# A change to a kernel

A Trainium2 kernel in raw Bass. Each change is traced through the code before it is run; then its result is given, and at the end why.

## The inputs

From the reference program:

~~~python
kernel_name = 'mk_xattn_ffn_d1_seqx_r4_842b16'
~~~

The reference program's inputs, by name, type and shape:

~~~text
x: float32 [8, 512, 256]
ctx_1024: float32 [8, 512, 256]
L0_xattn_wq: float32 [256, 256]
L0_xattn_bq: float32 [256]
L0_xattn_wk: float32 [256, 256]
L0_xattn_bk: float32 [256]
L0_xattn_wv: float32 [256, 256]
L0_xattn_bv: float32 [256]
L0_xattn_wo: float32 [256, 256]
L0_xattn_bo: float32 [256]
L0_ffn_Wg: float32 [256, 8]
L0_ffn_bg: float32 [8]
L0_ffn_W1: float32 [8, 256, 512]
L0_ffn_b1: float32 [8, 512]
L0_ffn_W2: float32 [8, 512, 256]
L0_ffn_b2: float32 [8, 256]
~~~

## The kernel

This version passes the check below. Parts that the changes do not touch are left out, as marked.

~~~python
from contextlib import ExitStack
import concourse.bass as bass
import concourse.mybir as mybir
from concourse.alu_op_type import AluOpType as ALU
ACT = mybir.ActivationFunctionType
AX = mybir.AxisListType
F32 = mybir.dt.float32
F32R = mybir.dt.float32r
BF16 = mybir.dt.bfloat16
I32 = mybir.dt.int32
P = 128
B, S, D = 8, 512, 256
H, DH = 16, 16
NT = S // P
DC = D // P
HPG = 4
NG = H // HPG
HPF = P // DH
EPS = 1e-5
SCALE = DH ** -0.5
HALF = 64
PARTS = 3
ROW_M = 3 * DH
SLOTS = NT * HPG
PREP = {(0, 0): "CT0", (0, 2): "CT1", (0, 12): "K0", (0, 14): "XT0", (1, 0): "XT1", (1, 2): "Q0",
        (2, 0): "V0", (2, 2): "V1", (2, 8): "K1", (2, 10): "Q1"}
POST = {(0, 8): "AT0", (0, 10): "AT1", (1, 9): "OP0", (1, 12): "OP1",
        (2, 12): "XG0", (2, 14): "XG1", (3, 0): "LG", (3, 9): "PX"}
EACH = {4: "MT", 6: "OT"}
LN = {(0, 0): "stats0", (0, 2): "stats1", (0, 4): "sums", (0, 8): "apply0", (0, 10): "apply1", (0, 12): "bias"}
LN2 = {(1, 13): "stats0", (1, 15): "stats1", (2, 1): "sums", (2, 6): "apply0", (2, 8): "apply1"}
ROUTE_EXP, ROUTE_TOP, ROUTE_GATES = (3, 2), (3, 4), (3, 7)
E, TOPK, HID = 8, 2, 512
HC = HID // P
TEMP, GATE_EPS = 5.0, 1e-9
TOKENS = B * S
CAP = TOKENS + P
ROWS = E * CAP + P
GATE0, TOKEN, ROW_W = D, D + E, D + E + 1
NO_TOKEN = 1 << 20
TILES = -(-(TOKENS * TOPK // P + E - 1) // 8) * 8
RING = 4
AHEAD = 8
def settle(eng, passed):
    eng.sem_inc(passed, 1)
class Chain:
    def __init__(self, eng, sem, length, n):
        self.eng, self.sem, self.length, self.base, self.k = eng, sem, length, length * n, 0
    def link(self, instruction):
        self.k += 1
        instruction.then_inc(self.sem, 1)
        self.eng.wait_ge(self.sem, self.base + self.k)
    def end(self):
        assert self.k == self.length, (self.k, self.length)
def schedule(g, s, prep, post, first):
    out = []
    if EACH.get(s) == "MT" and (prep or g < NG - 1):
        out.append("MT")
    if EACH.get(s) == "OT" and not (first and g == 0):
        out.append("OT")
    if prep and (g, s) in PREP:
        out.append(PREP[g, s])
    if post and (g, s) in POST:
        out.append(POST[g, s])
    return out
def build(nc, x, ctx_kv, wqT, bq, wkT, bk, wvT, bv, woT, bo, wg, bg, w1, b1, w2, b2, out):
    with ExitStack() as stack:
        def sb(name, shape, dt=F32):
            return stack.enter_context(nc.sbuf_tensor(name, shape, dt))
        def sem(name):
            return stack.enter_context(nc.semaphore(name))
        with ExitStack() as unsplit:
            x_all = unsplit.enter_context(nc.sbuf_tensor("x_all", [P, B * NT, D], F32))
            w1_sb = unsplit.enter_context(nc.sbuf_tensor("w1_sb", [P, E, DC, HID], F32))
# ... lines 75 to 78 left out
        before = sb("before", [P, P], BF16)
# ... lines 80 to 85 left out
        pad = sb("pad", [P, ROW_W])
# ... lines 87 to 129 left out
        with ExitStack() as attention:
            def att(name, shape, dt=F32):
                return attention.enter_context(nc.sbuf_tensor(name, shape, dt))
# ... lines 133 to 160 left out
        b2_sb = sb("b2_sb", [P, E, D])
# ... lines 162 to 180 left out
        ps_max = [stack.enter_context(nc.psum_tensor(f"ps_max{n}", [P, 2, S], F32)) for n in range(2)]
        ps_st = [stack.enter_context(nc.psum_tensor(f"ps_st{n}", [P, S], F32)) for n in range(2)]
        ps_pv = stack.enter_context(nc.psum_tensor("ps_pv", [P, S], F32))
        ps_x = stack.enter_context(nc.psum_tensor("ps_x", [P, S], F32))
# ... lines 185 to 187 left out
        q_dram = nc.dram_tensor("q_dram", (B, 2, PARTS * DH, 2, 2, 2, S), F32).ap()
        k_dram = nc.dram_tensor("k_dram", (B, 2, PARTS * DH, 2, 2, 2, S), F32).ap()
        xs_dram = nc.dram_tensor("xs_dram", (ROWS, ROW_W), F32).ap()
# ... lines 191 to 193 left out
        names = ["XT0", "XT1", "CT0", "CT1", "Q0", "K0", "Q1", "K1", "V0", "V1", "MT", "OT",
                 "AT0", "AT1", "OP0", "OP1", "XG0", "XG1", "LG", "PX", "CN"]
        full = {n: sem(f"full_{n}") for n in names}
        done = {n: sem(f"done_{n}") for n in names}
        weights_in = sem("weights_in")
        x0_in, x_in, kv_in = sem("x0_in"), sem("x_in"), sem("kv_in")
        ones_set, ident_set, bq_scaled = sem("ones_set"), sem("ident_set"), sem("bq_scaled")
        ones_in = sem("ones_in")
        max_full, max_free = sem("max_full"), sem("max_free")
        st_full, exp_done = sem("st_full"), sem("exp_done")
        pv_done, o_out = sem("pv_done"), sem("o_out")
        split_done = sem("split_done")
        stored = sem("stored")
        stack_in = [sem(f"stack_in{g}") for g in range(NG)]
        m_in = [sem(f"m_in{g}") for g in range(NG)]
        v_in = sem("v_in")
        stats_done, rstd_done, xn_done = sem("stats_done"), sem("rstd_done"), sem("xn_done")
        ln_chain, ot_chain, pool_chain = sem("ln_chain"), sem("ot_chain"), sem("pool_chain")
        bo_added = sem("bo_added")
        out_done = sem("out_done")
        pool_const = sem("pool_const")
        passed_dve, passed_pool, passed_sp = sem("passed_dve"), sem("passed_pool"), sem("passed_sp")
        ln2_chain, ln2_stats, rstd2_done, xg_done = sem("ln2_chain"), sem("ln2_stats"), sem("rstd2_done"), sem("xg_done")
        ga_chain, gb_chain, gg_chain = sem("ga_chain"), sem("gb_chain"), sem("gg_chain")
        gc_chain, tab_chain = sem("gc_chain"), sem("tab_chain")
# ... lines 219 to 223 left out
        w1_in, w2_in, b12_in = sem("w1_in"), sem("w2_in"), sem("b12_in")
# ... lines 225 to 228 left out
        f_h, f_h_out, f_gelu = sem("f_h"), sem("f_h_out"), sem("f_gelu")
        f_ht, f_ht_hi, f_ht_out = sem("f_ht"), sem("f_ht_hi"), sem("f_ht_out")
        f_y, f_y_out, f_scaled = sem("f_y"), sem("f_y_out"), sem("f_scaled")
        f_added = [sem(f"f_added{k}") for k in range(RING)]
        block = stack.enter_context(nc.Block())
        @block.sync
        def _(sp):
            def load_kv(b):
                if not (isinstance(b, int) and b == 0):
                    sp.wait_ge(full["CT1"], b)
                sp.dma_start(kv[:], kv_tiles[:, bass.ds(b * NT, NT), :]).then_inc(kv_in, 16)
            def load_stack(b, g, first=False):
                sp.wait_ge(stored, 2 * 16 * PARTS * (2 * b + g // 2 + 1))
                if not first:
                    sp.wait_ge(st_full, SLOTS * (NG * (b - 1) + g) + SLOTS)
                    sp.wait_ge(max_full, (SLOTS // 2) * (NG * (b - 1) + g) + SLOTS // 2)
                settle(sp, passed_sp)
                for h in range(2):
                    for dst, src in ((q_st, q_dram), (k_st, k_dram)):
                        sp.dma_start(dst[HALF * h:HALF * h + ROW_M, 2 * g:2 * g + 2, :].bitcast(F32),
                                     src[bass.ds(b, 1), g // 2, :, g % 2, :, h, :].rearrange("o d r s -> (o d) r s")
                                     ).then_inc(stack_in[g], 16)
                    sp.dma_start(q_st[HALF * h + ROW_M:HALF * h + ROW_M + 1, 2 * g:2 * g + 2, :].bitcast(F32).rearrange("o r (c d) -> o (r c) d", d=D),
                                 pad[0:1, 0:D].unsqueeze(1).to_broadcast([1, 2 * S // D, D])).then_inc(stack_in[g], 16)
            def store_parts(b, f):
                sp.wait_ge(split_done, 4 * (2 * b + f + 1))
                settle(sp, passed_sp)
                for n, (dram, order) in enumerate(((q_dram, (qk_hi, qk_hi, qk_lo)), (k_dram, (qk_hi, qk_lo, qk_hi)))):
                    for part, src in enumerate(order):
                        sp.dma_start(dram[bass.ds(b, 1), f, part * DH:(part + 1) * DH].rearrange("o d g r h s -> (o d g r h) s"),
                                     src[:, n, :].bitcast(F32)).then_inc(stored, 16)
            def put_max(v_b, g):
                sp.wait_ge(done["MT"], NG * v_b + g + 1)
                for j in range(HPG):
                    row = HALF * (j % 2) + ROW_M
                    sp.dma_start(q_st[row:row + 1, 2 * g + j // 2, :].bitcast(F32),
                                 mT[j:j + 1, g % 2, :].bitcast(F32)).then_inc(m_in[g], 16)
            def store_out(b):
                sp.wait_ge(done["OP0"], b + 1)
                sp.wait_ge(done["OP1"], b + 1)
                sp.dma_start(out_tiles[:, bass.ds(b * NT, NT), :],
                             x_all[:, bass.ds(b * NT, NT), :]).then_inc(out_done, 16)
            def load_w2(e, last=False):
                sp.wait_ge(out_done, 16 * (e + 1))
                sp.wait_ge(xg_done, NT * (e + 1))
                sp.dma_start(x_all[:, bass.ds(e * NT, NT), :],
                             w2[bass.ds(e, 1)].rearrange("o (c p) d -> p (o c) d", p=P)).then_inc(w2_last if last else w2_in, 16)
            def body(i, prep, post, first=False):
                if prep:
                    load_kv(i + 1)
                if not first:
                    load_stack(i, 3)
                put_max(i, 1)
                put_max(i, 2)
                if prep:
                    store_parts(i + 1, 0)
                    load_stack(i + 1, 0)
                    load_stack(i + 1, 1)
                put_max(i, 3)
                if post:
                    store_out(i - 1)
                if prep:
                    store_parts(i + 1, 1)
                    load_stack(i + 1, 2)
                    put_max(i + 1, 0)
                if post:
                    load_w2(i - 1)
            sp.dma_start(x_all[:, 0:NT, :], x_tiles[:, 0:NT, :]).then_inc(x0_in, 16)
            load_kv(0)
            for dst, src in ((wq_sb, wqT), (wk_sb, wkT), (wv_sb, wvT), (wo_sb, woT)):
                sp.dma_start(dst[:], src.rearrange("(c p) n -> p c n", p=P)).then_inc(weights_in, 16)
            sp.dma_start(wg_sb[:], wg.rearrange("(c p) e -> p c e", p=P)).then_inc(weights_in, 16)
            sp.dma_start(bg_sb[:], bg.partition_broadcast(P)).then_inc(weights_in, 16)
            for dst, src in ((bq_sb, bq), (bk_sb, bk)):
                sp.dma_start(dst[:], src.rearrange("(c p) -> p c", p=P), allow_slow_non_contiguous=True).then_inc(weights_in, 16)
            for dst, src in ((bv_sb, bv), (bo_sb, bo)):
                sp.dma_start(dst[:], src.partition_broadcast(P)).then_inc(weights_in, 16)
            sp.wait_ge(ones_set, 4)
            for h in range(2):
                row = HALF * h + ROW_M
                sp.dma_start(k_st[row:row + 1, :, :].bitcast(F32), ones_row[:].unsqueeze(1).to_broadcast([1, H // 2, S])).then_inc(ones_in, 16)
            sp.dma_start(x_all[:, NT:, :], x_tiles[:, NT:, :]).then_inc(x_in, 16)
            sp.dma_start(w1_sb[:], w1.rearrange("e (c p) h -> p e c h", p=P)).then_inc(w1_in, 16)
            sp.wait_ge(pool_const, 12)
            sp.dma_start(xs_dram[E * CAP:, :], pad[:]).then_inc(dummy_in, 16)
            store_parts(0, 0)
            load_stack(0, 0, True)
            load_stack(0, 1, True)
            store_parts(0, 1)
            load_stack(0, 2, True)
            load_stack(0, 3, True)
            put_max(0, 0)
            body(0, True, False, True)
            body(1, True, True)
            with sp.Fori(2, B - 1) as i:
                body(i, True, True)
            sp.wait_ge(full["V1"], B)
            sp.wait_ge(stored, 2 * 16 * PARTS * 2 * B)
            sp.dma_start(b1_sb[:], b1.rearrange("e h -> (e h)").partition_broadcast(P).rearrange("p (e h) -> p e h", e=E)).then_inc(b12_in, 16)
            sp.dma_start(b2_sb[:], b2.rearrange("e h -> (e h)").partition_broadcast(P).rearrange("p (e h) -> p e h", e=E)).then_inc(b12_in, 16)
            body(B - 1, False, True)
            store_out(B - 1)
            load_w2(B - 1, last=True)
            sp.wait_ge(tab_done, 1)
            sp.wait_ge(dummy_in, 16)
            sp.wait_ge(scattered, 16 * TOPK * NT * B)
            sp.wait_ge(padded, 16 * E)
            def load_rows(j0, q=0, first=False):
                for k in range(AHEAD):
                    j = j0 + k
                    if not first:
                        sp.wait_ge(f_added[k % RING], 16 * (AHEAD // RING * (q - 1) + k // RING + 1))
                    row = sp.value_load(row_tab[0:1, bass.ds(j, 1)], min_val=0, max_val=ROWS - P)
                    sp.dma_start(xs[:, k, :], xs_dram[bass.ds(row, P), :]).then_inc(xs_in[k], 16)
# ... lines 343 to 346 left out
        def _(pool):
            nc.gpsimd.memset(ones_row[:], 1.0).then_inc(ones_set, 1)
            nc.gpsimd.memset(pad[:], 0.0).then_inc(ones_set, 1)
            for st in (q_st, k_st):
                nc.gpsimd.memset(st[:].bitcast(F32), 0.0).then_inc(ones_set, 1)
# ... lines 352 to 373 left out
            nc.gpsimd.tensor_scalar(region[:], region[:], 8.0, None, ALU.mult).then_inc(pool_const, 1)
            nc.gpsimd.memset(pad[:, TOKEN:TOKEN + 1].bitcast(I32), NO_TOKEN).then_inc(pool_const, 1)
            def ln2(b):
                pool.wait_ge(ln2_stats, b + 1)
                nc.gpsimd.tensor_tensor(rstd2[:], veps2[:], mhalf[:], ALU.pow).then_inc(rstd2_done, 1)
            def scatter(b):
                pool.wait_ge(rows_done, b + 1)
                settle(pool, passed_pool)
                for k in range(TOPK):
                    for t in range(NT):
                        pool.indirect_dma_start(out=xs_dram, out_offset=bass.IndirectOffsetOnAxis(ap=rows[:, k, t:t + 1], axis=0),
                                                in_=xg[:, t, :], in_offset=None).then_inc(scattered, 16)
            def ln(b):
                pool.wait_ge(stats_done, b + 1)
                nc.gpsimd.tensor_tensor(rstd[:], veps[:], mhalf[:], ALU.pow).then_inc(rstd_done, 1)
            def split(b, n, f):
                k = 2 * b + f
                pool.wait_ge(done[("Q", "K")[n] + str(f)], b + 1)
                if not (isinstance(b, int) and b == 0 and f == 0):
                    pool.wait_ge(stored, 2 * 16 * PARTS * k)
                settle(pool, passed_pool)
                nc.gpsimd.tensor_copy(qk_hi[:, n, :], qk32[:, n, :]).then_inc(split_done, 1)
                pool.wait_ge(split_done, 4 * k + 2 * (1 - n) + 1)
                nc.gpsimd.tensor_tensor(qk_lo[:, n, :], qk32[:, n, :], qk_hi[:, n, :].bitcast(F32),
                                        ALU.subtract).then_inc(split_done, 1)
            def place_v(b, g):
                if g == 0:
                    pool.wait_ge(done["V1"], b + 1)
                if not (isinstance(b, int) and b == 0):
                    pool.wait_ge(pv_done, NT * (NG * (b - 1) + g) + NT)
                settle(pool, passed_pool)
                nc.gpsimd.tensor_copy(
                    v_aug[:, :, HPG * g:HPG * (g + 1), 0:DH],
                    v_flat[:, :, P // 2 * g:P // 2 * (g + 1)].rearrange("p t (h d) -> p t h d", d=DH)).then_inc(v_in, 1)
            def body(i, prep, post, first=False):
                if prep:
                    ln(i + 1)
                if not first:
                    place_v(i, 3)
                if prep:
                    split(i + 1, 1, 0)
                    split(i + 1, 0, 0)
                if post:
                    ln2(i - 1)
                if prep:
                    place_v(i + 1, 0)
                    place_v(i + 1, 1)
                    split(i + 1, 1, 1)
                    split(i + 1, 0, 1)
                    place_v(i + 1, 2)
                if post:
                    scatter(i - 1)
            ln(0)
            for f in range(2):
                for n in (1, 0):
                    split(0, n, f)
            for g in range(NG):
                place_v(0, g)
            body(0, True, False, True)
            body(1, True, True)
            with pool.Fori(2, B - 1) as i:
                body(i, True, True)
            body(B - 1, False, True)
            ln2(B - 1)
            scatter(B - 1)
            pool.wait_ge(pad_rows_done, 1)
            for e in range(E):
                pool.indirect_dma_start(out=xs_dram, out_offset=bass.IndirectOffsetOnAxis(ap=pad_rows[:, e:e + 1], axis=0),
                                        in_=pad[:], in_offset=None).then_inc(padded, 16)
            pool.wait_ge(out_done, 16 * B)
            token_bound = pool.to_reg(TOKENS - 1)
# ... lines 445 to 466 left out
        def _(act):
# ... lines 468 to 470 left out
            def misc(name, b, u, g):
                kind, n = name[:2], name[2:]
                if kind == "XT" or kind == "CT":
                    act.wait_ge(full[name], b + 1)
                    if not (isinstance(b, int) and b == 0):
                        act.wait_ge(full["Q1" if kind == "XT" else "V1"], b)
                    dst = (xnT if kind == "XT" else kvT)[:, int(n), :]
                    nc.scalar.copy(dst, ps_x[:]).then_inc(done[name], 1)
                elif name[0] in "QK":
                    f = int(name[1])
                    act.wait_ge(full[name], b + 1)
                    if not (isinstance(b, int) and b == 0 and f == 0):
                        act.wait_ge(split_done, 4 * (2 * b + f))
                    if name[0] == "Q":
                        nc.scalar.activation(qk32[:, 0, :], ps_x[:], ACT.Identity, bias=bq_sb[:, f:f + 1],
                                             scale=SCALE).then_inc(done[name], 1)
                    else:
                        nc.scalar.activation(qk32[:, 1, :], ps_x[:], ACT.Identity,
                                             bias=bk_sb[:, f:f + 1]).then_inc(done[name], 1)
                elif name == "MT":
                    v = u + 1
                    vg = (g + 1) % NG
                    act.wait_ge(full["MT"], v + 1)
                    if not (isinstance(v, int) and v < 2):
                        vb = b if g >= 1 else b - 1
                        act.wait_ge(m_in[(vg - 2) % NG], 64 * (vb + 1))
                    nc.scalar.copy(mT[:, vg % 2, :], ps_x[0:HPG, :]).then_inc(done["MT"], 1)
                elif kind == "XG":
                    act.wait_ge(full[name], b + 1)
                    if not (isinstance(b, int) and b == 0):
                        act.wait_ge(full["LG"], b)
                    nc.scalar.copy(xgT[:, int(n), :], ps_x[:]).then_inc(done[name], 1)
                elif kind == "AT":
                    act.wait_ge(full[name], b + 1)
                    if not (isinstance(b, int) and b == 0):
                        act.wait_ge(full["OP1"], b)
                    nc.scalar.copy(attnT[:, int(n), :], ps_x[:]).then_inc(done[name], 1)
            def route_exp(b):
                act.wait_ge(exp_in, b + 1)
                nc.scalar.activation(ex[:], ld[:], ACT.Exp, scale=1.0 / TEMP).then_inc(exp_out, 1)
            def take_o(u):
                act.wait_ge(pv_done, NT * (u + 1))
                if not (isinstance(u, int) and u == 0):
                    act.wait_ge(full["OT"], u)
                nc.scalar.copy(oT[:], ps_pv[:]).then_inc(o_out, 1)
            def body(i, prep, post, first=False):
                for g in range(NG):
                    u = NG * i + g
                    for s in range(SLOTS):
                        kt, j = divmod(s, HPG)
                        act.wait_ge(st_full, SLOTS * u + s + 1)
                        if j == 0 and not (first and g == 0):
                            act.wait_ge(pv_done, NT * (u - 1) + kt + 1)
                        nc.scalar.activation(probs[:, kt, j, :], ps_st[s % 2][:], ACT.Exp).then_inc(exp_done, 1)
                        if s == 3 and not (first and g == 0):
                            take_o(u - 1)
                        if post and (g, s) == ROUTE_EXP:
                            route_exp(i - 1)
                        for name in schedule(g, s, prep, post, first):
                            if name == "MT":
                                misc(name, i, u, g)
                            elif name in PREP.values():
                                misc(name, i + 1, u, g)
                            elif name in POST.values():
                                misc(name, i - 1, u, g)
# ... lines 536 to 546 left out
            def high_w1(e):
                nc.scalar.copy(w1_hi[:, e], w1_sb[:, e]).then_inc(w_hi_done, 1)
            def high_w2(e):
                nc.scalar.copy(w2_hi[:, e], x_all[:, e * NT:(e + 1) * NT, :]).then_inc(w_hi_done, 1)
# ... lines 551 to 565 left out
            def high_xt(j, k, two):
                act.wait_ge(f_xt, j + 1)
                if two:
                    act.wait_ge(f_h, j - 1)
                nc.scalar.copy(xsT_hi[:, k % 2], ps_xt[k % 2][:, 0:DC * P].rearrange("p (c t) -> p c t", t=P)).then_inc(f_xt_hi, 1)
            def high_ht(j, k, two):
                act.wait_ge(f_ht, j + 1)
                if two:
                    act.wait_ge(f_y, j - 1)
                nc.scalar.copy(hT_hi[:, k % 2], ps_ht[k % 2].rearrange("p (c t) -> p c t", t=P)).then_inc(f_ht_hi, 1)
            def gelu(j, k, two):
                act.wait_ge(f_h_out, j + 1)
                if two:
                    act.wait_ge(f_ht, j - 1)
                nc.scalar.activation(h_act[:, k % 2, :], h_pre[:, k % 2, :], ACT.Gelu).then_inc(f_gelu, 1)
            def experts(j0, first=False, last=False):
                for k in range(AHEAD):
                    j = j0 + k
                    if not (last and k >= AHEAD - 2):
                        high_xt(j + 2, k, True)
                    high_ht(j, k, not (first and k < 2))
                    if not (last and k == AHEAD - 1):
                        gelu(j + 1, k + 1, not (first and k < 1))
# ... lines 589 to 596 left out
        def _(dve):
            def reduce_max(v, g, pair):
                dve.wait_ge(max_full, (SLOTS // 2) * v + pair + 1)
                if pair == 0 and not (isinstance(v, int) and v < 2):
                    dve.wait_ge(full["MT"], v - 1)
                nc.vector.tensor_reduce(negm[:, g % 2, pair // 2, 2 * (pair % 2):2 * (pair % 2) + 2],
                                        ps_max[pair % 2][:], AX.X, ALU.max, negate=True).then_inc(max_free, 1)
            def x_tile(b, t):
                return x_all[:, bass.ds(b * NT + t, 1), :].rearrange("p o d -> p (o d)")
            def ln(part, b):
                if part[:5] == "stats":
                    n = int(part[5])
                    if n == 0:
                        if isinstance(b, int) and b == 0:
                            dve.wait_ge(x0_in, 16)
                        else:
                            dve.wait_ge(x_in, 16)
                    for t in (2 * n, 2 * n + 1):
                        last = nc.vector.bn_stats(stats[:, t, :], x_tile(b, t))
                    last.then_inc(ln_chain, 1)
                elif part == "sums":
                    dve.wait_ge(ln_chain, 3 * b + 2)
                    settle(dve, passed_dve)
                    for t in range(NT):
                        last = nc.vector.bn_aggr(mv[:, t, :], stats[:, t, :])
                    last.then_inc(ln_chain, 1)
                    dve.wait_ge(ln_chain, 3 * b + 3)
                    nc.vector.tensor_scalar(veps[:], mv[:, :, 1], EPS, None, ALU.add).then_inc(stats_done, 1)
                elif part[:5] == "apply":
                    n = int(part[5])
                    if n == 0:
                        dve.wait_ge(rstd_done, b + 1)
                        if not (isinstance(b, int) and b == 0):
                            dve.wait_ge(full["XT1"], b)
                    for t in (2 * n, 2 * n + 1):
                        nc.vector.tensor_scalar(xn[:, t, :], x_tile(b, t), mv[:, t, 0:1], rstd[:, t:t + 1],
                                                ALU.subtract, ALU.mult).then_inc(xn_done, 1)
                else:
                    add_bo(b)
            def add_bo(b):
                dve.wait_ge(xn_done, NT * (b + 1))
                xs = x_all[:, bass.ds(b * NT, NT), :]
                nc.vector.tensor_tensor(xs, xs, bo_sb[:].unsqueeze(1).to_broadcast([P, NT, D]), ALU.add).then_inc(bo_added, 1)
            def misc(name, b, g):
                if name[0] == "V":
                    n = int(name[1])
                    dve.wait_ge(full[name], b + 1)
                    if not (isinstance(b, int) and b == 0):
                        dve.wait_ge(v_in, NG * b)
                    nc.vector.tensor_tensor(v_flat[:, 2 * n:2 * n + 2, :],
                                            ps_x[:].rearrange("p (t d) -> p t d", d=D),
                                            bv_sb[:].unsqueeze(1).to_broadcast([P, 2, D]), ALU.add).then_inc(done[name], 1)
                elif name == "OT":
                    n = NG * b + g
                    dve.wait_ge(full["OT"], n + 1)
                    if g == 0 and not (isinstance(b, int) and b == 0):
                        dve.wait_ge(full["AT1"], b)
                    o = ps_x[:].rearrange("p (t h e) -> p t h e", t=NT, h=HPG)
                    c = Chain(dve, ot_chain, 1, n)
                    c.link(nc.vector.reciprocal(rden[:].rearrange("p (t h) -> p t h", h=HPG), o[:, :, :, DH]))
                    c.end()
                    nc.vector.tensor_tensor(
                        attn[:, :, HPG * DH * g:HPG * DH * (g + 1)].rearrange("p t (h d) -> p t h d", d=DH),
                        o[:, :, :, 0:DH],
                        rden[:].rearrange("p (t h) -> p t h", h=HPG).unsqueeze(3).to_broadcast([P, NT, HPG, DH]),
                        ALU.mult).then_inc(done["OT"], 1)
                elif name == "LG":
                    route_logits(b)
                elif name == "PX":
                    route_rows(b)
                elif name[:2] == "OP":
                    n = int(name[2])
                    dve.wait_ge(full[name], b + 1)
                    dve.wait_ge(bo_added, b + 1)
                    xs = x_all[:, bass.ds(b * NT + 2 * n, 2), :]
                    nc.vector.tensor_tensor(xs, xs, ps_x[:].rearrange("p (t d) -> p t d", d=D), ALU.add).then_inc(done[name], 1)
            def ln2(part, b):
                if part[:5] == "stats":
                    n = int(part[5])
                    dve.wait_ge(done["OP0" if n == 0 else "OP1"], b + 1)
                    settle(dve, passed_dve)
                    for t in (2 * n, 2 * n + 1):
                        last = nc.vector.bn_stats(stats2[:, t, :], x_tile(b, t))
                    last.then_inc(ln2_chain, 1)
                elif part == "sums":
                    dve.wait_ge(ln2_chain, 3 * b + 2)
                    settle(dve, passed_dve)
                    for t in range(NT):
                        last = nc.vector.bn_aggr(mv2[:, t, :], stats2[:, t, :])
                    last.then_inc(ln2_chain, 1)
                    dve.wait_ge(ln2_chain, 3 * b + 3)
                    nc.vector.tensor_scalar(veps2[:], mv2[:, :, 1], EPS, None, ALU.add).then_inc(ln2_stats, 1)
                else:
                    n = int(part[5])
                    if n == 0:
                        dve.wait_ge(rstd2_done, b + 1)
                        if not (isinstance(b, int) and b == 0):
                            dve.wait_ge(scattered, 16 * TOPK * NT * b)
                            dve.wait_ge(full["XG1"], b)
                            dve.wait_ge(token_chain, 2 * b)
                        else:
                            dve.wait_ge(pool_const, 12)
                        nc.vector.tensor_copy(xg[:, :, TOKEN].bitcast(I32), token[:]).then_inc(token_chain, 1)
                    for t in (2 * n, 2 * n + 1):
                        nc.vector.tensor_scalar(xg[:, t, 0:D], x_tile(b, t), mv2[:, t, 0:1], rstd2[:, t:t + 1],
                                                ALU.subtract, ALU.mult).then_inc(xg_done, 1)
                    if n == 1:
                        dve.wait_ge(token_chain, 2 * b + 1)
                        nc.vector.tensor_scalar(token[:], token[:], float(S), None, ALU.add).then_inc(token_chain, 1)
            def over(ap):
                return ap.unsqueeze(2).to_broadcast([P, NT, E])
            def over_tiles(ap):
                return ap.unsqueeze(1).to_broadcast([P, NT, E])
            def route_logits(b):
                if not (isinstance(b, int) and b == 0):
                    dve.wait_ge(exp_out, b)
                dve.wait_ge(full["LG"], b + 1)
                nc.vector.tensor_tensor(lg[:], ps_x[:, 0:NT * E].rearrange("p (t e) -> p t e", e=E), over_tiles(bg_sb[:]),
                                        ALU.add).then_inc(done["LG"], 1)
                dve.wait_ge(done["LG"], b + 1)
                c = Chain(dve, ga_chain, 1, b)
                c.link(nc.vector.tensor_reduce(lmax[:], lg[:], AX.X, ALU.max))
                c.end()
                nc.vector.tensor_tensor(ld[:], lg[:], over(lmax[:]), ALU.subtract).then_inc(exp_in, 1)
# ... lines 721 to 739 left out
            def route_gates(b):
                v = nc.vector
                c = Chain(dve, gg_chain, 2, b)
                c.link(v.scalar_tensor_tensor(gsum[:], top[0][:], GATE_EPS, top[1][:], ALU.add, ALU.add))
                c.link(v.reciprocal(grec[:], gsum[:]))
                dve.wait_ge(chosen_done, b + 1)
                v.tensor_tensor(gated[:], pr[:], chosen[:], ALU.mult).then_inc(gated_done, 1)
                dve.wait_ge(gated_done, b + 1)
                v.tensor_tensor(xg[:, :, GATE0:GATE0 + E], gated[:], over(grec[:]), ALU.mult).then_inc(gates_done, 1)
                c.end()
            def route_rows(b):
# ... lines 751 to 753 left out
                v.tensor_tensor(row_of[:], ps_x[:, 0:NT * E].rearrange("p (t e) -> p t e", e=E), over_tiles(region[:]),
                                ALU.add).then_inc(done["PX"], 1)
                dve.wait_ge(done["PX"], b + 1)
                c = Chain(dve, gc_chain, 6, b)
                for k in range(TOPK):
# ... lines 759 to 764 left out
                dve.sem_inc(rows_done, 1)
            def body(i, prep, post, first=False):
                for g in range(NG):
                    u = NG * i + g
                    for s in range(SLOTS):
                        if s % 2 and (prep or g < 2):
                            reduce_max(u + 2, (g + 2) % NG, s // 2)
                        if prep and (g, s) in LN:
                            ln(LN[g, s], i + 1)
                        if post and (g, s) in LN2:
                            ln2(LN2[g, s], i - 1)
                        if post and (g, s) == ROUTE_TOP:
                            route_top(i - 1)
                        if post and (g, s) == ROUTE_GATES:
                            route_gates(i - 1)
                        for name in schedule(g, s, prep, post, first):
                            if name == "OT":
                                misc(name, i if g else i - 1, (g - 1) % NG)
                            elif name in PREP.values():
                                misc(name, i + 1, g)
                            elif name in POST.values():
                                misc(name, i - 1, g)
# ... lines 787 to 804 left out
            def low_w1(e):
                dve.wait_ge(w_hi_done, e + 1)
                nc.vector.tensor_tensor(w1_lo[:, e], w1_sb[:, e], w1_hi[:, e].bitcast(F32),
                                        ALU.subtract).then_inc(w_split, 1)
            def low_w2(e):
                dve.wait_ge(w_hi_done, E + e + 1)
                x = x_all[:, e * NT:(e + 1) * NT, :]
                nc.vector.tensor_tensor(w2_lo[:, e], x, w2_hi[:, e].bitcast(F32), ALU.subtract).then_inc(w_split, 1)
# ... lines 813 to 852 left out
            def expert_of(j):
                return dve.value_load(e_tab[0:1, bass.ds(j, 1)], min_val=0, max_val=E - 1)
            def low_xt(j, k):
                dve.wait_ge(f_xt_hi, j + 1)
                v.tensor_tensor(xsT_lo[:, k % 2], ps_xt[k % 2][:, 0:DC * P].rearrange("p (c t) -> p c t", t=P),
                                xsT_hi[:, k % 2].bitcast(F32), ALU.subtract).then_inc(f_xt_out, 1)
            def low_ht(j, k):
                dve.wait_ge(f_ht_hi, j + 1)
                v.tensor_tensor(hT_lo[:, k % 2], ps_ht[k % 2].rearrange("p (c t) -> p c t", t=P),
                                hT_hi[:, k % 2].bitcast(F32), ALU.subtract).then_inc(f_ht_out, 1)
            def take_h(j, k, two, e):
                dve.wait_ge(f_h, j + 1)
                if two:
                    dve.wait_ge(f_gelu, j - 1)
                v.tensor_tensor(h_pre[:, k % 2, :], ps_h[k % 2],
                                b1_sb[:, bass.ds(e, 1), :].rearrange("p o h -> p (o h)"), ALU.add).then_inc(f_h_out, 1)
            def take_y(j, k, two, q, e):
                dve.wait_ge(f_y, j + 1)
                if two:
                    dve.wait_ge(f_scaled, j - 1)
                v.tensor_tensor(y_raw[:, k % 2, :], ps_y[k % 2][:, 0:D],
                                b2_sb[:, bass.ds(e, 1), :].rearrange("p o h -> p (o h)"), ALU.add).then_inc(f_y_out, 1)
                dve.wait_ge(f_y_out, j + 1)
                if not (isinstance(q, int) and AHEAD * q + k < RING):
                    dve.wait_ge(f_added[k % RING], 16 * (AHEAD // RING * q + k // RING))
                v.tensor_scalar(y_sb[:, k % RING, :], y_raw[:, k % 2, :],
                                xs[:, k % AHEAD, bass.ds(e + GATE0, 1)], None, ALU.mult).then_inc(f_scaled, 1)
# ... lines 880 to 904 left out
        def _(pe):
            last = [None]
            def claim(name, value):
                if last[0] is not None:
                    pe.wait_ge(done[last[0][0]], last[0][1])
                last[0] = (name, value)
            def score(b, g, qt, j):
                lo, pr = HALF * (j % 2), 2 * g + j // 2
                pair = (HPG * qt + j) // 2
                v = NG * b + g
                if j == 0 and qt == 0:
                    pe.wait_ge(stack_in[g], 16 * 6 * (b + 1))
                if j % 2 == 0 and not (isinstance(v, int) and v == 0 and pair < 2):
                    pe.wait_ge(max_free, (SLOTS // 2) * v + pair - 1)
                mm = nc.tensor.matmul(ps_max[pair % 2][:, j % 2, :], q_st[lo:lo + HALF, pr, qt * P:(qt + 1) * P],
                                      k_st[lo:lo + HALF, pr, :], start=True, stop=True)
                if j % 2:
                    mm.then_inc(max_full, 1)
            def score_t(u, b, g, kt, j, first):
                lo, pr = HALF * (j % 2), 2 * g + j // 2
                s = HPG * kt + j
                if s == 0:
                    pe.wait_ge(m_in[g], 64 * (b + 1))
                if not (first and s < 2):
                    pe.wait_ge(exp_done, SLOTS * u + s - 1)
                nc.tensor.matmul(ps_st[s % 2][:], k_st[lo:lo + HALF, pr, kt * P:(kt + 1) * P],
                                 q_st[lo:lo + HALF, pr, :], start=True, stop=True).then_inc(st_full, 1)
            def pv(u, b, g, kt):
                pe.wait_ge(exp_done, SLOTS * u + HPG * (kt + 1))
                if kt == 0:
                    if not (isinstance(u, int) and u == 0):
                        pe.wait_ge(o_out, u)
                    pe.wait_ge(v_in, NG * b + g + 1)
                for j in range(HPG):
                    mm = nc.tensor.matmul(ps_pv[2 * DH * j:2 * DH * (j + 1), :], v_aug[:, kt, HPG * g + j, :],
                                          probs[:, kt, j, :], start=(kt == 0), stop=(kt == NT - 1))
                mm.then_inc(pv_done, 1)
            def misc(name, b, u, g):
# ... lines 943 to 951 left out
                elif name[0] in "QK":
                    f = int(name[1])
                    w, act_t, t_name = (wq_sb, xnT, "XT1") if name[0] == "Q" else (wk_sb, kvT, "CT1")
                    claim(name, b + 1)
                    pe.wait_ge(done[t_name], b + 1)
                    for c in range(DC):
                        mm = nc.tensor.matmul(ps_x[:], w[:, c, f * P:(f + 1) * P], act_t[:, c, :],
                                              start=(c == 0), stop=(c == DC - 1))
                    mm.then_inc(full[name], 1)
                elif name[0] == "V" or name[:2] == "OP":
                    w, act_t = (wv_sb, kvT) if name[0] == "V" else (wo_sb, attnT)
                    n = int(name[-1])
                    claim(name, b + 1)
                    pe.wait_ge(done["CT1" if name[0] == "V" else "AT1"], b + 1)
                    for h in range(2):
                        for c in range(DC):
# ... lines 968 to 978 left out
                elif name == "LG":
                    claim(name, b + 1)
                    pe.wait_ge(done["XG1"], b + 1)
                    for t in range(NT):
                        for c in range(DC):
# ... lines 984 to 998 left out
                elif name == "MT":
                    claim("MT", u + 2)
                    pe.wait_ge(max_free, (SLOTS // 2) * (u + 2))
                    for qt in range(NT):
                        mm = nc.tensor.transpose(ps_x[0:HPG, qt * P:(qt + 1) * P], negm[:, (g + 1) % 2, qt, :], ident[:])
                    mm.then_inc(full["MT"], 1)
                elif name == "OT":
                    claim("OT", u)
                    pe.wait_ge(o_out, u)
                    for qt in range(NT):
                        mm = nc.tensor.transpose(ps_x[:, qt * P:(qt + 1) * P], oT[:, qt * P:(qt + 1) * P], ident[:])
                    mm.then_inc(full["OT"], 1)
            def body(i, prep, post, first=False):
                for g in range(NG):
                    u = NG * i + g
                    for s in range(SLOTS):
                        kt, j = divmod(s, HPG)
                        score_t(u, i, g, kt, j, first and g == 0)
                        if prep or g < 2:
                            score(i if g < 2 else i + 1, (g + 2) % NG, kt, j)
                        if s == 2 and not (first and g == 0):
                            pv(u - 1, i if g else i - 1, (g - 1) % NG, NT - 1)
                        if s % HPG == 2 and s > 2:
                            pv(u, i, g, s // HPG - 1)
                        for name in schedule(g, s, prep, post, first):
                            if name in ("MT", "OT"):
                                misc(name, i, u, g)
                            elif name in PREP.values():
                                misc(name, i + 1, u, g)
                            elif name in POST.values():
                                misc(name, i - 1, u, g)
            pe.wait_ge(ident_set, 1)
            pe.wait_ge(weights_in, 16 * 10)
            for name in ("CT0", "CT1", "K0", "XT0", "XT1", "Q0", "K1", "Q1", "V0", "V1"):
                misc(name, 0, 0, 0)
            for v in range(2):
                for s in range(SLOTS):
                    score(0, v, s // HPG, s % HPG)
                if v == 0:
                    misc("MT", 0, -1, 3)
            pe.wait_ge(ones_in, 32)
            body(0, True, False, True)
            body(1, True, True)
            assert last[0] == ("PX", 1)
            with pe.Fori(2, B - 1) as i:
                last[0] = ("PX", i - 1)
                body(i, True, True)
            last[0] = ("PX", B - 2)
            body(B - 1, False, True)
            pv(NG * B - 1, B - 1, NG - 1, NT - 1)
            misc("OT", B - 1, NG * B, 0)
            for name in ("AT0", "AT1", "OP0", "OP1", "XG0", "XG1", "LG", "PX", "CN"):
                misc(name, B - 1, 0, 0)
            pe.wait_ge(tab_done, 1)
            def expert_of(j):
                return pe.value_load(e_tab[0:1, bass.ds(j, 1)], min_val=0, max_val=E - 1)
            def turn_x(j0, k, two):
                j = j0 + k
                pe.wait_ge(xs_in[k % AHEAD], 16 * (q_of[0] + k // AHEAD + 1))
                if two:
                    pe.wait_ge(f_xt_out, j - 1)
                for c in range(DC):
                    mm = nc.tensor.transpose(ps_xt[k % 2][:, c * P:(c + 1) * P], xs[:, k % AHEAD, c * P:(c + 1) * P], ident[:])
                mm.then_inc(f_xt, 1)
            def hidden(j, k, two, e):
                pe.wait_ge(f_xt_out, j + 1)
                if two:
                    pe.wait_ge(f_h_out, j - 1)
                terms = [(x, w, c) for c in range(DC) for x, w in ((xsT_hi, w1_hi), (xsT_hi, w1_lo), (xsT_lo, w1_hi))]
                for n, (x, w, c) in enumerate(terms):
                    mm = nc.tensor.matmul(ps_h[k % 2], x[:, k % 2, c, :], w[:, bass.ds(e, 1), c, :].rearrange("p o h -> p (o h)"),
                                          start=(n == 0), stop=(n == len(terms) - 1))
                mm.then_inc(f_h, 1)
            def turn_h(j, k, two):
                pe.wait_ge(f_gelu, j + 1)
                if two:
                    pe.wait_ge(f_ht_out, j - 1)
                for c in range(HC):
                    mm = nc.tensor.transpose(ps_ht[k % 2][:, c * P:(c + 1) * P], h_act[:, k % 2, c * P:(c + 1) * P], ident[:])
                mm.then_inc(f_ht, 1)
            def output(j, k, two, e):
                pe.wait_ge(f_ht_out, j + 1)
                if two:
                    pe.wait_ge(f_y_out, j - 1)
                terms = [(h, w, c) for c in range(HC) for h, w in ((hT_hi, w2_hi), (hT_hi, w2_lo), (hT_lo, w2_hi))]
                for n, (h, w, c) in enumerate(terms):
                    mm = nc.tensor.matmul(ps_y[k % 2][:, 0:D], h[:, k % 2, c, :], w[:, bass.ds(e, 1), c, :].rearrange("p o d -> p (o d)"),
                                          start=(n == 0), stop=(n == len(terms) - 1))
                mm.then_inc(f_y, 1)
# ... lines 1088 to 1115 left out
INPUTS = ["x", "ctx_1024", "L0_xattn_wq", "L0_xattn_bq", "L0_xattn_wk", "L0_xattn_bk", "L0_xattn_wv", "L0_xattn_bv",
          "L0_xattn_wo", "L0_xattn_bo", "L0_ffn_Wg", "L0_ffn_bg", "L0_ffn_W1", "L0_ffn_b1", "L0_ffn_W2", "L0_ffn_b2"]
def kernel(**inputs):
# ... lines 1119 to 1123 left out
    for name in INPUTS:
# ... lines 1125 to 1132 left out
        args.append(nc.dram_tensor(f"in_{name}", a.shape, mybir.dt.from_np(a.dtype), kind="ExternalInput").ap())
    out = nc.dram_tensor("out_0", (TOKENS, D), F32, kind="ExternalOutput").ap()
# ... lines 1135 to 1138 left out
~~~

## The check

Each version is built for the chip and then run in the instruction-level simulator with its race detector on. The run must end, and the outputs must be finite and agree with the reference within bounds. A version can fail by a data race, a semaphore race, a deadlock, NaN or inf, wrong values, a read of memory that it has not written, or a refusal by the build. The simulator fills memory that was never written with NaN and refuses most reads of bytes that still belong to an earlier tile. The race detector takes semaphore waits and drains, with what follows from them, as order. Queue order serves between TensorE's matmuls and transposes, except in the row-tile case below; on another engine it does not order a compute instruction's write after an earlier compute instruction's read, whatever the distance. It also counts as data races, when nothing orders them, two engines on one PSUM bank and 32-partition quadrant, reads included; two matmuls from different row tiles of one tiling mode into one bank and quadrant; and two Pool instructions in which different Q7 cores both read or both write the same 16 partitions, the cores being counted from each operand's start partition. A wait on an engine's compute instruction covers its earlier compute instructions. Most reads of SBUF or PSUM bytes last written under another tensor's name are refused, padding included.

## Change 1, to the kernel above

~~~diff
--- before.py
+++ after.py
@@ -22,14 +22,14 @@
 PARTS = 3
 ROW_M = 3 * DH
 SLOTS = NT * HPG
-PREP = {(0, 0): "CT0", (0, 2): "CT1", (0, 12): "K0", (0, 14): "XT0", (1, 0): "XT1", (1, 2): "Q0",
-        (2, 0): "V0", (2, 2): "V1", (2, 8): "K1", (2, 10): "Q1"}
-POST = {(0, 8): "AT0", (0, 10): "AT1", (1, 9): "OP0", (1, 12): "OP1",
-        (2, 12): "XG0", (2, 14): "XG1", (3, 0): "LG", (3, 9): "PX"}
-EACH = {4: "MT", 6: "OT"}
-LN = {(0, 0): "stats0", (0, 2): "stats1", (0, 4): "sums", (0, 8): "apply0", (0, 10): "apply1", (0, 12): "bias"}
-LN2 = {(1, 13): "stats0", (1, 15): "stats1", (2, 1): "sums", (2, 6): "apply0", (2, 8): "apply1"}
-ROUTE_EXP, ROUTE_TOP, ROUTE_GATES = (3, 2), (3, 4), (3, 7)
+PREP = {(0, 0): "CT0", (0, 2): "CT1", (0, 9): "K0", (0, 11): "XT0", (0, 13): "XT1", (0, 15): "Q0",
+        (2, 0): "K1", (2, 2): "Q1", (3, 11): "V0", (3, 13): "V1"}
+POST = {(1, 1): "AT0", (1, 3): "AT1", (1, 9): "OP0", (1, 12): "OP1",
+        (2, 9): "XG0", (2, 11): "XG1", (2, 14): "LG", (3, 9): "PX"}
+EACH = {5: "MT", 7: "OT"}
+LN = {(0, 0): "stats0", (0, 2): "stats1", (0, 4): "sums", (0, 8): "apply0", (0, 10): "apply1", (0, 14): "bias"}
+LN2 = {(1, 11): "stats0", (1, 13): "stats1", (1, 15): "sums", (2, 4): "apply0", (2, 6): "apply1"}
+ROUTE_EXP, ROUTE_TOP, ROUTE_GATES = (3, 0), (3, 2), (3, 6)
 E, TOPK, HID = 8, 2, 512
 HC = HID // P
 TEMP, GATE_EPS = 5.0, 1e-9
@@ -203,7 +203,7 @@
         st_full, exp_done = sem("st_full"), sem("exp_done")
         pv_done, o_out = sem("pv_done"), sem("o_out")
         split_done = sem("split_done")
-        stored = sem("stored")
+        q_stored, k_stored = sem("q_stored"), sem("k_stored")
         stack_in = [sem(f"stack_in{g}") for g in range(NG)]
         m_in = [sem(f"m_in{g}") for g in range(NG)]
         v_in = sem("v_in")
@@ -238,22 +238,23 @@
                     sp.wait_ge(full["CT1"], b)
                 sp.dma_start(kv[:], kv_tiles[:, bass.ds(b * NT, NT), :]).then_inc(kv_in, 16)
             def load_stack(b, g, first=False):
-                sp.wait_ge(stored, 2 * 16 * PARTS * (2 * b + g // 2 + 1))
                 if not first:
                     sp.wait_ge(st_full, SLOTS * (NG * (b - 1) + g) + SLOTS)
                     sp.wait_ge(max_full, (SLOTS // 2) * (NG * (b - 1) + g) + SLOTS // 2)
-                settle(sp, passed_sp)
-                for h in range(2):
-                    for dst, src in ((q_st, q_dram), (k_st, k_dram)):
+                for dst, src, stored in ((k_st, k_dram, k_stored), (q_st, q_dram, q_stored)):
+                    sp.wait_ge(stored, 16 * PARTS * (2 * b + g // 2 + 1))
+                    settle(sp, passed_sp)
+                    for h in range(2):
                         sp.dma_start(dst[HALF * h:HALF * h + ROW_M, 2 * g:2 * g + 2, :].bitcast(F32),
                                      src[bass.ds(b, 1), g // 2, :, g % 2, :, h, :].rearrange("o d r s -> (o d) r s")
                                      ).then_inc(stack_in[g], 16)
-                    sp.dma_start(q_st[HALF * h + ROW_M:HALF * h + ROW_M + 1, 2 * g:2 * g + 2, :].bitcast(F32).rearrange("o r (c d) -> o (r c) d", d=D),
-                                 pad[0:1, 0:D].unsqueeze(1).to_broadcast([1, 2 * S // D, D])).then_inc(stack_in[g], 16)
+                        if dst is q_st:
+                            sp.dma_start(q_st[HALF * h + ROW_M:HALF * h + ROW_M + 1, 2 * g:2 * g + 2, :].bitcast(F32).rearrange("o r (c d) -> o (r c) d", d=D),
+                                         pad[0:1, 0:D].unsqueeze(1).to_broadcast([1, 2 * S // D, D])).then_inc(stack_in[g], 16)
             def store_parts(b, f):
-                sp.wait_ge(split_done, 4 * (2 * b + f + 1))
-                settle(sp, passed_sp)
-                for n, (dram, order) in enumerate(((q_dram, (qk_hi, qk_hi, qk_lo)), (k_dram, (qk_hi, qk_lo, qk_hi)))):
+                for n, dram, order, stored in ((1, k_dram, (qk_hi, qk_lo, qk_hi), k_stored), (0, q_dram, (qk_hi, qk_hi, qk_lo), q_stored)):
+                    sp.wait_ge(split_done, 4 * (2 * b + f) + 2 * (2 - n))
+                    settle(sp, passed_sp)
                     for part, src in enumerate(order):
                         sp.dma_start(dram[bass.ds(b, 1), f, part * DH:(part + 1) * DH].rearrange("o d g r h s -> (o d g r h) s"),
                                      src[:, n, :].bitcast(F32)).then_inc(stored, 16)
@@ -279,16 +280,18 @@
                 if not first:
                     load_stack(i, 3)
                 put_max(i, 1)
+                if prep:
+                    store_parts(i + 1, 0)
                 put_max(i, 2)
                 if prep:
-                    store_parts(i + 1, 0)
                     load_stack(i + 1, 0)
                     load_stack(i + 1, 1)
                 put_max(i, 3)
+                if prep:
+                    store_parts(i + 1, 1)
                 if post:
                     store_out(i - 1)
                 if prep:
-                    store_parts(i + 1, 1)
                     load_stack(i + 1, 2)
                     put_max(i + 1, 0)
                 if post:
@@ -322,8 +325,8 @@
             body(1, True, True)
             with sp.Fori(2, B - 1) as i:
                 body(i, True, True)
-            sp.wait_ge(full["V1"], B)
-            sp.wait_ge(stored, 2 * 16 * PARTS * 2 * B)
+            sp.wait_ge(done["V1"], B)
+            sp.wait_ge(q_stored, 16 * PARTS * 2 * B)
             sp.dma_start(b1_sb[:], b1.rearrange("e h -> (e h)").partition_broadcast(P).rearrange("p (e h) -> p e h", e=E)).then_inc(b12_in, 16)
             sp.dma_start(b2_sb[:], b2.rearrange("e h -> (e h)").partition_broadcast(P).rearrange("p (e h) -> p e h", e=E)).then_inc(b12_in, 16)
             body(B - 1, False, True)
@@ -390,7 +393,7 @@
                 k = 2 * b + f
                 pool.wait_ge(done[("Q", "K")[n] + str(f)], b + 1)
                 if not (isinstance(b, int) and b == 0 and f == 0):
-                    pool.wait_ge(stored, 2 * 16 * PARTS * k)
+                    pool.wait_ge((q_stored, k_stored)[n], 16 * PARTS * k)
                 settle(pool, passed_pool)
                 nc.gpsimd.tensor_copy(qk_hi[:, n, :], qk32[:, n, :]).then_inc(split_done, 1)
                 pool.wait_ge(split_done, 4 * k + 2 * (1 - n) + 1)
@@ -416,13 +419,13 @@
                 if post:
                     ln2(i - 1)
                 if prep:
-                    place_v(i + 1, 0)
-                    place_v(i + 1, 1)
                     split(i + 1, 1, 1)
                     split(i + 1, 0, 1)
-                    place_v(i + 1, 2)
                 if post:
                     scatter(i - 1)
+                if prep:
+                    for g in range(3):
+                        place_v(i + 1, g)
             ln(0)
             for f in range(2):
                 for n in (1, 0):
@@ -1039,11 +1042,11 @@
             pe.wait_ge(ones_in, 32)
             body(0, True, False, True)
             body(1, True, True)
-            assert last[0] == ("PX", 1)
+            assert last[0] == ("V1", 3)
             with pe.Fori(2, B - 1) as i:
-                last[0] = ("PX", i - 1)
+                last[0] = ("V1", i + 1)
                 body(i, True, True)
-            last[0] = ("PX", B - 2)
+            last[0] = ("V1", B)
             body(B - 1, False, True)
             pv(NG * B - 1, B - 1, NG - 1, NT - 1)
             misc("OT", B - 1, NG * B, 0)
~~~

### Trace

1. The hunks in order.
 - Tables: `PREP`, `POST`, `EACH`, `LN`, `LN2` and `ROUTE_*` move slots. They decide the order of uses of the `ps_x` bank on PE, ACT and DVE.
 - Semaphores: `stored` becomes `q_stored` and `k_stored`.
 - `load_stack`: K is loaded before Q, each after its own wait; the pad row goes with Q.
 - `store_parts`: K first, with a `split_done` wait per tensor.
 - SP `body`: `store_parts(i+1, 0)` moves before `put_max(i, 2)`, and `store_parts(i+1, 1)` before `store_out`.
 - Before the `b1_sb` and `b2_sb` loads: `done["V1"]` and `q_stored`.
 - Pool `split`: waits on its own store semaphore.
 - Pool `body`: `place_v` 0 to 2 move after `scatter`.
 - PE: the hand-carried `last[0]` becomes V1.

2. Do the tables collide? `schedule` appends MT, OT, PREP, POST in one fixed order on all three engines. Slots 5 and 7 hold no PREP or POST entry. PREP has (0,0), (0,2), (0,9), (0,11), (0,13), (0,15), (2,0), (2,2), (3,11), (3,13); POST has (1,1), (1,3), (1,9), (1,12), (2,9), (2,11), (2,14), (3,9). None coincide, and all 10 and 8 names remain.

3. Is `ps_x` still guarded across the loop edge? The last use in a body with prep is V1 at (3,13), called with b=i+1, so `claim(name, b + 1)` records i+2. After `body(1)` that is ("V1", 3), as asserted. At loop entry i=2 the carried value is i+1=3; at i=6 it is 7; before `body(7)` it is B=8. All match. In `body(7)` prep is off, and PX closes it with its natural value.

4. LN chain for batch i+1. Stats run at (0,0) and (0,2), sums at (0,4), apply at (0,8) and (0,10). XT0 at (0,11) needs all four tiles, already issued by DVE at (0,10). `apply0` waits `full["XT1"] >= b`, which the previous body's (0,13) supplies. Bias at (0,14) waits `xn_done` for NT*(b+1), covering both readers of `x_all`, and OP at (1,9) waits `bo_added`. Q0 at (0,15) waits `done["XT1"]`, copied at (0,13). The XT branch on PE is left out.

5. Can CT copies overwrite `kvT` too early? ACT waits `full["V1"] >= b`. V1 is now the last of K0, K1, V0, V1 on PE, so this wait covers every reader. XT waits Q1, the last reader of `xnT`.

6. AT moves to (1,1) and (1,3). Batch i-1's last OT is at (0,7). The intermediate K0 claim waits `done["OT"]` before PE reaches AT0; in the last body AT0's predecessor is OT or an MT/OT chain ending in it. So even without its hidden lines PE has the order. Does OT of group 0 of batch i overwrite `attn` before AT1 reads it? It runs at (1,7) and waits `full["AT1"] >= b`; AT1 is at (1,3), earlier on PE, so neither race nor cycle.

7. LN2. OP0 (1,9) precedes stats0 (1,11), and OP1 (1,12) precedes stats1 (1,13); both wait `done`. Sums at (1,15) wait `ln2_chain` 3b+2, covering older reads of `mv2`. `apply0` (2,4) needs Pool's `ln2`, which sits behind `split(i+1, 0, 0)`, fed by Q0 at (0,15): reachable. It also waits `scattered` for batch i-2, issued by Pool in the previous body. XG0 (2,9) follows apply1 (2,6).

8. Routing. LG (2,14), exp (3,0), top (3,2), gates (3,6), PX (3,9) keep their sequence. ACT at (3,0) waits `exp_in`, produced by DVE at (2,14), which needs LG from PE at (2,14), which needs XG1's copy at (2,11). All are earlier slots. Before rewriting `lg`, DVE waits `exp_out >= b`, covering the previous `ld` read. Parts of `route_top` and `route_rows` are left out.

9. `split_done` counts. With k=2b+f, K high gives 4k+1, K low 4k+2, Q high 4k+3, Q low 4k+4. `store_parts` waits 4k+2*(2-n): 4k+2 for n=1 and 4k+4 for n=0. At k=0: 2 and 4. At k=15: 62 and 64. One engine increments it in order.

10. Could a later DMA fill a store count? Each tensor posts 3*16=48 per k. Pool's `split` waits 48k before overwriting `qk_hi[:, n]` and `qk_lo[:, n]`; the next stores need that very split, so nothing else is in flight. For `load_stack(i+1, 0)` the wait is 48*(2i+3), exactly what has been issued, since `store_parts(i+1, 1)` comes later on SP. Groups 2 and 3 wait 48*(2i+4), again exact. As the Trainium skill says of DMA semaphores, only the full increment shows that data landed, and two DMAs in flight can mislead a partial wait; here each wait is for the full total.

11. `stack_in[g]`: per half K, Q and pad, so 6 DMAs, matching `16 * 6 * (b + 1)`. The pad row replaces an old maximum only after `st_full` and `max_full` for that group. `pad` was set before SP's `pool_const` wait.

12. SP cycles. `store_parts(i+1, 0)` now stands before `put_max(i, 2)`. It needs K0 and Q0 at (0,9) and (0,15); these need group 0 only, whose maxima are already placed. `put_max(i, 1)`, needed at (1,0), is earlier. `put_max(i, 2)` needs MT at (1,5) and serves (2,0). `load_stack(i+1, 1)` needs scores through (1,15), before PE's (3,0) use. `store_parts(i+1, 1)` needs K1, Q1 at (2,0), (2,2), with Pool's `ln2` fed at (1,15). `put_max(i+1, 0)` needs MT at (3,5). No wait points backward.

13. Pool cycles. `scatter(i-1)` waits PX at (3,9), then `place_v(i+1, 0)` waits V1 at (3,13) and `pv_done` for 4i. Group 2 needs pv finished at (3,2). PE first needs the new V at (0,6) of the next body. DVE's V write waits `v_in >= NG*b`, which `place_v(i, 3)` completes after pv at (0,2). In `body(0)` the value 4 comes from the four initial calls. The next `ln(i+2)` on Pool precedes apply at (0,8): reachable.

14. Early reuse for `b1_sb` and `b2_sb`. V1 used to precede K1, so the store wait implied that V1 was consumed; the new `done["V1"] >= 8` states it and covers DVE's `bv_sb` read. Is the missing `k_stored` total a hole? `load_stack(7, 2)` in SP's i=6 trip already waited 48*16=768 on it. `v_flat` is read later by `place_v(7, 3)` under the earlier order too; the allocations themselves are left out.

15. Same-engine write after read: `rden` is rewritten only after `full["OT"]`, and PE's claims before that include the previous `done["OT"]`. `negm` has its `full["MT"]` wait and `mT` its `m_in` wait; moving MT to slot 5 changes neither count.

16. No fault was found. The riskiest access is the load over retired attention storage, closed in the printed lines by `sp.wait_ge(done["V1"], B)` and the K wait inside `load_stack`. The forecast is a pass, with residual doubt for the hidden allocations and routing lines.

Verdict before the run: it passes the check (chance of passing: 87 in 100).

### Result

The version passed the check.

## Why change 1 passed

A near version failed with a data race:

~~~text
RaceCondition: Single-core race (core 0)
WRITE(b2_sb) without proper synchronization with prior op READ(bv_sb) which is DVE instruction #697, but this WRITE is only synchronized with DVE instructions through #695. The current op is SDMA packets on HWDGE queue of SP (qSPDynamicHW) engines 0,1,2,3,4,5,6,7,8,9,10,11,12,13,14,15 (#435 on engine 0).
Prior Instruction I-4136 : DVE TensorTensor wait:S[v_in]>=R[DVE_tmp_3716] out=[dt.float32@v_flat_set+512:[[1024, 128], [1, 512]]] in=[dt.float32@ps_x_set:[[512, 128], [1, 512]], dt.float32@bv_sb_set:[[256, 128], [0, 2], [1, 256]]] op=AluOpType.add  update:S[done_V1]++1
[cut]
~~~

From that version to this one:

~~~diff
--- before.py
+++ after.py
@@ -326,5 +326,5 @@
             with sp.Fori(2, B - 1) as i:
                 body(i, True, True)
-            sp.wait_ge(full["V1"], B)
+            sp.wait_ge(done["V1"], B)
             sp.wait_ge(q_stored, 16 * PARTS * 2 * B)
             sp.dma_start(b1_sb[:], b1.rearrange("e h -> (e h)").partition_broadcast(P).rearrange("p (e h) -> p e h", e=E)).then_inc(b12_in, 16)
~~~

The change is safest to judge at the reuse of attention storage. The message shows `b2_sb` lying over `bv_sb`, which DVE reads in its V1 add.

Before the change, V1 stood at (2, 2), ahead of K1 and Q1. The full `stored` total needed Q1's split, so PE had passed the `claim` of MT at (2, 4), the first use of `ps_x` after V1, which waits for `done["V1"]`. `full["V1"]` together with that total was therefore enough.

The new `PREP` puts V1 at (3, 13), after Q1. Now `q_stored` says nothing about V1's add, and `full["V1"]` reports only the matmul that feeds it. The line `sp.wait_ge(done["V1"], B)` orders the `b2_sb` load after the add itself.

The near version kept `sp.wait_ge(full["V1"], B)`. Its message names exactly this pair: WRITE(b2_sb) on SP's queue against READ(bv_sb) by DVE #697, the TensorTensor that updates `done_V1`, with DVE ordered only through #695.

The rule comes from the message, and the Bass code's waits fit it: overwriting what another engine reads needs waits or drains from which the reader's completion follows, and a wait on its producer's completion alone does not give that.

On a chip. No chip run of this version is shown, and a pass in the simulator leaves that open.

The trace in hindsight. The forecast was right. Step 14 decided it: it saw that V1 used to precede K1, that the store total then implied V1 was consumed, and that `done["V1"] >= 8` now covers the `bv_sb` read. The recounts hold: 48 per k for each tensor, 48*16=768 for the K total, 62 and 64 for `split_done` at k=15, and carried values 3, 7 and 8 for V1. Steps 4, 6 and 8 lean partly on left-out `misc` and routing lines, and step 14 on left-out allocations. The pass settles these for the simulator; the near message also confirms the overlap of `b2_sb` and `bv_sb`.

To carry over. When a reschedule moves an operation past the ones whose later waits implied that its reader had finished, check every reuse of that reader's storage for a wait on the reader's own completion semaphore rather than its producer's.
